# Register-addressed row loads extended to the even windows of layer 1, with byte offsets precomputed on ScalarE and the row work split between the sync and scalar queues

A Trainium2 kernel in raw Bass, reviewed for correctness before it was run.

## The reference

~~~python
import numpy as np
import jax
import jax.numpy as jnp
def _softmax(x, axis=-1):
    return jax.nn.softmax(x, axis=axis)
def _gelu(x):
    return jax.nn.gelu(x, approximate=True)
def _silu(x):
    return jax.nn.silu(x)
def _sigmoid(x):
    return jax.nn.sigmoid(x)
def _layernorm(x, axis=-1, eps=1e-05):
    m = jnp.mean(x, axis=axis, keepdims=True)
    v = jnp.var(x, axis=axis, keepdims=True)
    return (x - m) / jnp.sqrt(v + eps)
def _scatter_add(tgt, idx, src, axis=0):
    return tgt.at[idx].add(src)
def _segment_sum(src, seg, n):
    return jax.ops.segment_sum(src, seg, n)
kernel_name = 'mk_gnn_preln_d2_gnn_r8_53c5c5'
def setup_inputs(seed: int=0):
    np.random.seed(seed)
    _w = jnp.asarray
    def _rec_inputs():
        import jax
        import jax.numpy as jnp
        _gk = jax.random.key(seed)
        x = -0.000202 + 1 * jax.random.normal(jax.random.fold_in(_gk, 1), (12500, 64), jnp.float32)
        _s = jax.random.randint(jax.random.fold_in(_gk, 2), (200000,), 0, 12500, jnp.int32)
        _d = jax.random.randint(jax.random.fold_in(_gk, 3), (200000,), 0, 12500, jnp.int32)
        _loop = jnp.arange(12500, dtype=jnp.int32)
        src = jnp.concatenate([_s, _d, _loop])
        dst = jnp.concatenate([_d, _s, _loop])
        _o = jnp.argsort(dst, stable=True)
        src = src[_o]
        dst = dst[_o]
        edge_type_65 = jax.random.randint(jax.random.fold_in(_gk, 13), (412500,), 0, 65, jnp.int32)
        return (x, src, dst, edge_type_65)
    x, src, dst, edge_type_65 = _rec_inputs()
    def _L0_gnn_setup():
        import jax, jax.numpy as jnp
        import numpy as np
        N_SRC = 12500
        N_DST = 12500
        N_EDGES = 200000
        D = 64
        key = jax.random.key(seed)
        k1, k2, k3 = jax.random.split(key, 3)
        src_emb = jax.random.normal(k1, (N_SRC, D), dtype=jnp.float32)
        edge_src = jax.random.randint(k2, (N_EDGES,), 0, N_SRC, dtype=jnp.int64)
        edge_dst = jax.random.randint(k3, (N_EDGES,), 0, N_DST, dtype=jnp.int64)
        return {'src_emb': src_emb, 'edge_src': edge_src, 'edge_dst': edge_dst, 'n_dst': N_DST}
    _L0_gnn_all = _L0_gnn_setup()
    _L0_gnn_in = {k: v for k, v in _L0_gnn_all.items() if k in ()}
    del _L0_gnn_all
    def _L1_gnn_setup():
        import jax, jax.numpy as jnp
        import numpy as np
        N, E, D, R, L = (6250, 75000, 64, 65, 2)
        def _rgcn_conv(x, src, dst, edge_type, W_r, W_root, b):
            n, d = x.shape
            r = W_r.shape[0]
            seg = dst * r + edge_type
            msg = x[src]
            agg = jax.ops.segment_sum(msg, seg, num_segments=n * r).reshape(n, r, d)
            cnt = jax.ops.segment_sum(jnp.ones((msg.shape[0],), x.dtype), seg, num_segments=n * r).reshape(n, r, 1)
            mean = agg / jnp.maximum(cnt, 1.0)
            out = jnp.einsum('nrd,rdk->nk', mean, W_r)
            return out + x @ W_root + b
        key = jax.random.key(seed)
        ks = jax.random.split(key, 10)
        x = jax.random.normal(ks[0], (N, D), dtype=jnp.float32)
        edge_index = jax.random.randint(ks[1], (2, E), 0, N, dtype=jnp.int64)
        edge_type = jax.random.randint(ks[2], (E,), 0, R, dtype=jnp.int64)
        s = 1.0 / np.sqrt(D)
        W = jax.random.normal(ks[3], (L, R, D, D), dtype=jnp.float32) * s
        root = jax.random.normal(ks[4], (L, D, D), dtype=jnp.float32) * s
        bias = jax.random.normal(ks[5], (L, D), dtype=jnp.float32) * 0.01
        res_W = jax.random.normal(ks[6], (L, D, D), dtype=jnp.float32) * s
        res_b = jax.random.normal(ks[7], (L, D), dtype=jnp.float32) * 0.01
        return {'x': x, 'edge_index': edge_index, 'edge_type': edge_type, 'W': W, 'root': root, 'bias': bias, 'res_W': res_W, 'res_b': res_b}
    _L1_gnn_all = _L1_gnn_setup()
    _L1_gnn_in = {k: v for k, v in _L1_gnn_all.items() if k in ('W', 'root', 'bias', 'res_W', 'res_b')}
    del _L1_gnn_all
    return {'x': x, 'src': src, 'dst': dst, 'edge_type_65': edge_type_65, 'L1_gnn_W': _L1_gnn_in['W'], 'L1_gnn_root': _L1_gnn_in['root'], 'L1_gnn_bias': _L1_gnn_in['bias'], 'L1_gnn_res_W': _L1_gnn_in['res_W'], 'L1_gnn_res_b': _L1_gnn_in['res_b']}
def reference(x, src, dst, edge_type_65, L1_gnn_W, L1_gnn_root, L1_gnn_bias, L1_gnn_res_W, L1_gnn_res_b):
    import jax
    import jax.numpy as jnp
    def _L0_gnn_ref(src_emb, edge_src, edge_dst, n_dst):
        import jax, jax.numpy as jnp
        import numpy as np
        N_SRC = 12500
        N_DST = 12500
        N_EDGES = 200000
        D = 64
        n_src = src_emb.shape[0]
        ones = jnp.ones(edge_src.shape[0], dtype=src_emb.dtype)
        out_deg = jax.ops.segment_sum(ones, edge_src, num_segments=n_src)
        in_deg = jax.ops.segment_sum(ones, edge_dst, num_segments=n_dst)
        src_norm = jnp.clip(out_deg, 1.0) ** (-0.5)
        dst_norm = jnp.clip(in_deg, 1.0) ** (-0.5)
        h_src = src_emb * src_norm[:, None]
        msgs = h_src[edge_src]
        agg = jax.ops.segment_sum(msgs, edge_dst, num_segments=n_dst)
        return agg * dst_norm[:, None]
    def _L1_gnn_ref(x, edge_index, edge_type, W, root, bias, res_W, res_b):
        import jax, jax.numpy as jnp
        import numpy as np
        N, E, D, R, L = (6250, 75000, 64, 65, 2)
        def _rgcn_conv(x, src, dst, edge_type, W_r, W_root, b):
            n, d = x.shape
            r = W_r.shape[0]
            seg = dst * r + edge_type
            msg = x[src]
            agg = jax.ops.segment_sum(msg, seg, num_segments=n * r).reshape(n, r, d)
            cnt = jax.ops.segment_sum(jnp.ones((msg.shape[0],), x.dtype), seg, num_segments=n * r).reshape(n, r, 1)
            mean = agg / jnp.maximum(cnt, 1.0)
            out = jnp.einsum('nrd,rdk->nk', mean, W_r)
            return out + x @ W_root + b
        src, dst = (edge_index[0], edge_index[1])
        h = x
        for l in range(W.shape[0]):
            conv = _rgcn_conv(h, src, dst, edge_type, W[l], root[l], bias[l])
            conv = jax.nn.relu(conv)
            res = jax.nn.relu(h @ res_W[l] + res_b[l])
            h = conv + res
        return h
    edge_index = jnp.stack([src, dst])
    h = jnp.maximum(_layernorm(x, axis=-1), 0.0)
    x = x + _L0_gnn_ref(h, src, dst, 12500)
    h = jnp.maximum(_layernorm(x, axis=-1), 0.0)
    x = x + _L1_gnn_ref(h, edge_index, edge_type_65, L1_gnn_W, L1_gnn_root, L1_gnn_bias, L1_gnn_res_W, L1_gnn_res_b)
    return x
_drawn_inputs = setup_inputs
def setup_inputs(seed=0):
    import zlib
    import numpy as np
    out = dict(_drawn_inputs(seed))
    spreads = {}
    factors = {'L1_gnn_bias': 8.0, 'L1_gnn_res_b': 23.448}
    for name, (base, spread) in spreads.items():
        noise = np.random.default_rng([zlib.crc32(name.encode()), seed]).standard_normal(out[name].shape)
        drawn = base * np.exp(spread * noise) if base else spread * noise
        out[name] = jnp.asarray(drawn.astype(out[name].dtype))
    for name, factor in factors.items():
        out[name] = (out[name] * factor).astype(out[name].dtype)
    return out
~~~

## The kernel before

This version passed the check below.

Parts that the change does not touch are left out, as marked.

~~~python
import concourse.bass as bass
from concourse import mybir
from collections import namedtuple
from contextlib import ExitStack
P = 128
W = P // 2
Turn = namedtuple("Turn", "s m n u v y s_half n_half h_half loads gathers then")
class Chain:
    def __init__(self, eng, sem):
        self.eng, self.sem, self.n, self.base = eng, sem, 0, 0
    def __call__(self, ins, wait_alone=None):
        self.n += 1
        ins.then_inc(self.sem, 1)
        if wait_alone:
            wait_alone(self.eng, self.sem, self.base + self.n)
        else:
            self.eng.wait_ge(self.sem, self.base + self.n)
    def enter(self, i, per):
        self.before, self.per = self.n, per
        self.base, self.n = i * per + self.before, 0
    def leave(self, rounds):
        assert self.n == self.per, (self.n, self.per)
        self.base, self.n = 0, self.before + rounds * self.per
def left_of(N):
    return P - N % P if W // 2 < N % P <= P - W // 2 else P // 2
def column_of(t, T, left):
    return (2 * t + 1) * P // (2 * T) + left - W // 2
def gnn_kernel(nc, N, E, R, D, x, src, dst, etype, rel_W, root, bias, res_W, res_b,
               tile_base, iota_row, part_col, ident_in, step_diff, out):
    f32, bf16, i32 = mybir.dt.float32, mybir.dt.bfloat16, mybir.dt.int32
    ALU, ACT, AX = mybir.AluOpType, mybir.ActivationFunctionType, mybir.AxisListType
    NB = -(-N // P)
    S = NB
    LEFT = left_of(N)
    OFF = P + LEFT
    TAILS = (S,) if LEFT + N % P == P else (S, S + 1)
    NBK = TAILS[-1] + 1
    T = -(-E // (P * S))
    J = 3
    ROOM = (J, 2 * J, 2 * J)
    K = T // J
    SIGNS = 4
    ET = S * T
    FULL = E // P
    REST = E - FULL * P
    CH = -(-(ET + 2 * T) // P)
    ETP = CH * P
    RUN = P + 1
    RX = R + 2
    YW = RX * D
    BANK = 512
    YC = -(-YW // BANK)
    SG = 3
    YG = -(-YC // SG)
    EPS = 1e-5
    KR = K + 2
    KS = K - 3
    ROW_LAYER = 2
    ROW_K = K - 1
    ROW_BATCH = 16
    ROW_HALF = P // 2
    BODY = (1, 0, 1, 1, 1, 1, 0, 1, 1, 1)
    BG, BH = sum(BODY), len(BODY)
    BODIES = (NBK - 5) // (BG + BH)
    LEAVE = NBK - 3 - BODIES * (BG + BH)
    LAST = LEAVE // 2 - (1 - LEAVE // 2 % 2)
    Q = 1 + BODIES * BG + LAST
    NH = NBK - 1 - Q
    ALONE = NH - 1 - BODIES * BH - LAST
    ND = P // 2
    CC = 8
    CHUNKS = ND // CC
    FILLS = 2 * CHUNKS
    FC = CC // 2
    NEAR = 4
    NE = NBK + NBK % 2
    BY_DVE = ((1, 1),)
    DVE_EVICTS = len(BY_DVE) * CHUNKS
    ACT_EVICTS = 2 * FILLS - DVE_EVICTS
    GB = 4
    GROUPS = -(-NH // GB)
    FAR_SRC = 1 << 14
    assert T == J * K and S % 2 == 0 and NBK * P * RX < 1 << 24
    assert FC * NBK <= BANK and N + OFF < FAR_SRC and Q % 2 == 0 and ALONE in range(4)
    HP_WORDS = NBK * 3 * D // 2
    XTRA = max(2 * GB * P, HP_WORDS + Q * T - 3 * ETP)
    HP0 = 3 * ETP + XTRA - HP_WORDS
    PAIR_BLOCKS = -(-2 * (HP_WORDS - ETP) // (3 * D))
    assert LAST > 1 and PAIR_BLOCKS < NBK
    CELLS = (FULL + (1 if REST else 0) + 1) * P
    ctx = ExitStack()
    with ctx:
        def sb(name, shape, dt):
            return ctx.enter_context(nc.sbuf_tensor(name, shape, dt))
        def pb(name):
            return ctx.enter_context(nc.psum_tensor(name, [P, BANK], f32))
        def sem(name):
            return ctx.enter_context(nc.semaphore(name))
        h0_table = nc.dram_tensor("h0_table", [NBK * P, D], f32, kind="Internal").ap()
        y_table = [nc.dram_tensor(f"y_table{l}", [NBK * P * RX, D], f32, kind="Internal").ap()
                   for l in range(2)]
        key_row = nc.dram_tensor("key_row", [1 + ETP, P], f32, kind="Internal").ap()
        w1_table = nc.dram_tensor("w1_table", [D, YW], f32, kind="Internal").ap()
        dump = nc.dram_tensor("dump", [P, 2, 16], f32, kind="Internal").ap()
# ... lines 105 to 177 left out
        QB = -(-NBK // 4)
        block_parts = [(b, min(b + QB, NBK)) for b in range(0, NBK, QB)]
        PARTS = len(block_parts)
# ... lines 181 to 211 left out
        LO_WORDS, HI_WORDS = CC * P // 2, CC * NE // 2
# ... lines 213 to 230 left out
        RC, OC = J * K * (D + 1), J * K * W
        odd_home = (w_raw[:, :], w_scr, w_scr)
        assert RC + OC <= YW
        def rows_of(l, u):
            if u == 0 or ROOM[l] == J:
                return rows
            return odd_home[l][:, 0:RC].rearrange("p (j k d) -> p j k d", j=J, k=K)
        def onehot_of(l, u):
            if u == 0 or ROOM[l] == J:
                return onehot
            return odd_home[l][:, RC:RC + OC].rearrange("p (j k n) -> p j k n", j=J, k=K)
        def idx_of(l, u, j):
            return idx_st[:, u * J + j, :]
        row_idx = [extra[0:1, u * P:(u + 1) * P] for u in range(2)]
        def pool_tiles(l, j, tiles):
            return [k for k in range(tiles) if not (l == ROW_LAYER and j == 0 and k == ROW_K)]
        def load_row_idx(eng, pair, u):
            at = (pair * 2 + u) * T + ROW_K
            eng.dma_start(row_idx[u].rearrange("p (e a) -> p e a", a=1),
                          col_table[1:2, :, bass.ds(at, 1)], allow_slow_non_contiguous=True)\
               .then_inc(row_idx_loaded[u], 16)
        def load_rows(eng, which, l, u, r0, n):
            for c0 in range(r0, r0 + n, ROW_BATCH):
                _, values = nc.values_load_multi_w_load_instructions(
                    row_idx[u][:, c0:c0 + ROW_BATCH], engines=[which], min_val=0, max_val=NBK * P * RX - 1,
                    skip_runtime_bounds_check_because="sources are clamped to the table, types lie below R")
                for r, value in enumerate(values, c0):
                    eng.dma_start(rows_of(l, u)[r:r + 1, 0, ROW_K, 0:D], y_table[l - 1][bass.ds(value, 1), :])\
                       .then_inc(rows_landed[u], 16)
        g_at = [0]
        def g_buf(n):
            g_at[0] += n
            return flat(onehot)[:, g_at[0] - n:g_at[0]]
        g_eq, g_dup, g_below, g_target_b = (g_buf(P) for _ in range(4))
        g_rows, g_old, g_new, g_block = (g_buf(D + 1) for _ in range(4))
        g_target, g_rank, g_cnt = (g_buf(1) for _ in range(3))
        g_edge, g_idx = g_buf(3).bitcast(i32), g_buf(3).bitcast(i32)
        TILES = FULL + (1 if REST else 0)
        BEYOND = 1 << 23
        FAR = 1 << 22
        sums_table = [None] + [nc.dram_tensor(f"sums_table{l}", [NBK * P, D + 1], f32, kind="Internal").ap()
                               for l in range(3)]
        cells_of = {name: nc.dram_tensor(f"{name}_cells", [CELLS], i32, kind="Internal").ap()
                    for name in ("src", "dst")}
        slot_table = nc.dram_tensor("slot_table", [GROUPS * GB * P, 2 * D], i32, kind="Internal").ap()
        col_table = nc.dram_tensor("col_table", [2, P, ETP], i32, kind="Internal").ap()
        pair_table = nc.dram_tensor("pair_table", [NB * P * R, 1], f32, kind="Internal").ap()
        sums_ps = [pb(f"sums_ps{i}") for i in range(2)]
        y_ps = [pb(f"y_ps{i}") for i in range(2)]
        t_ps = ctx.enter_context(nc.psum_tensor("t_ps", [P, 2 * BANK], bf16))
# ... lines 281 to 345 left out
        h0_saved = sem("h0_saved")
        w_loaded = [sem(f"w_loaded{l}") for l in range(2)]
        b_loaded = [sem(f"b_loaded{l}") for l in range(2)]
        w_ready = [sem(f"w_ready{l}") for l in range(2)]
        w1_saved = sem("w1_saved")
        pair_free = sem("pair_free")
        passed = sem("passed")
        out_saved = sem("out_saved")
        gathered = [[[sem(f"gathered{l}{u}{j}") for j in range(J)] for u in range(2)] for l in range(3)]
        rows_landed = [sem(f"rows_landed{u}") for u in range(2)]
        row_idx_loaded = [sem(f"row_idx_loaded{u}") for u in range(2)]
        idx_staged = [sem(f"idx_staged{l}") for l in range(3)]
        onehot_ready = [sem(f"onehot_ready{l}") for l in range(3)]
        agg_done = [sem(f"agg_done{l}") for l in range(3)]
        sums_read = [sem(f"sums_read{l}") for l in range(3)]
        block_done = [sem(f"block_done{l}") for l in range(3)]
        block_read = [sem(f"block_read{l}") for l in range(3)]
        h_ready = [sem(f"h_ready{l}") for l in range(3)]
        hT_done = [sem(f"hT_done{l}") for l in range(2)]
        hT_ready = [sem(f"hT_ready{l}") for l in range(2)]
# ... lines 366 to 373 left out
        N_CONST = 5
        LACK = [max(0, min(K, (S - 1) * T + (j + 1) * K - TILES)) for j in range(J)]
        HEAD = P - OFF % P
        XF = (N - HEAD) // P
        XR = N - HEAD - XF * P
        EVAC = 4
        TG = -(-CH // EVAC)
# ... lines 381 to 385 left out
        Y_AFTER = ((), (0, 1), range(2, YG))
# ... lines 387 to 398 left out
        FIRST = turns_from(0, 0, 0, (1,), BODY[0] if BODIES else 1)[0]
        LEAVING = turns_from(0, 1 + BODIES * BG, 1 + BODIES * BH, (1,) + (0,) * ALONE + (1,) * (LAST - 1), 0)
        def spread_root_at(n):
            return 2 * n + 2
        def wait_alone(eng, sem, value):
            eng.wait_ge(sem, value)
            eng.sem_inc(passed, 1)
        @block.sync
        def _(sp):
# ... lines 408 to 422 left out
            def load_column(name, of, ahead):
# ... lines 424 to 428 left out
                sp.dma_start(v[:, 0:c0, :], of[ahead:ahead + c0 * P * P].rearrange("(c p e) -> p c e", p=P, e=P))\
                  .then_inc(loaded[name], 16)
                sp.dma_start(v[0:r0, c0, :], of[ahead + c0 * P * P:ahead + full * P].rearrange("(p e) -> p e", e=P))\
                  .then_inc(loaded[name], 16)
                sp.dma_start(v[r0:r0 + 1, c0, 0:rest], of[ahead + full * P:E].rearrange("(p e) -> p e", p=1))\
                  .then_inc(loaded[name], 16)
            sp.wait_ge(fill, 7)
            load_column("src", src, 0)
            for to, of in ((iota_f, iota_row), (pcol, part_col), (tbase, tile_base), (ident, ident_in),
                           (diff, step_diff)):
                sp.dma_start(to if to is diff else to[:, :], of).then_inc(loaded["consts"], 16)
            load_column("dst", dst, 0)
            load_column("next", dst, 1)
            load_column("run", dst, RUN)
            load_column("type", etype, 0)
            sp.dma_start(x_sb[:, 2:XF + 2, :], x[HEAD:HEAD + XF * P, :].rearrange("(b p) d -> p b d", p=P))\
              .then_inc(loaded["x"], 16)
            sp.dma_start(x_sb[P - HEAD:P, 1, :], x[0:HEAD, :]).then_inc(loaded["x"], 16)
            if XR:
                sp.dma_start(x_sb[0:XR, XF + 2, :], x[HEAD + XF * P:N, :]).then_inc(loaded["x"], 16)
            for name, of in (("src", src), ("dst", dst)):
                to = cells_of[name]
# ... lines 451 to 463 left out
            def save_slots(g):
                n = min(GB, NH - g * GB)
                sp.wait_ge(slots_landed[g % 2], 32 * (sum(min(GB, NH - k * GB) for k in range(g % 2, g + 1, 2))))
                sp.dma_start(slot_table[g * GB * P:(g * GB + n) * P, :].rearrange("(k p) c -> p k c", p=P),
                             slots_of[:, g % 2, 0:n, :, :].rearrange("p k a d -> p k (a d)")).then_inc(slots_saved[g % 2], 16)
# ... lines 469 to 478 left out
            def load_slots(m, v):
                sp.dma_start(slots_in[:, v, :, :].rearrange("p a d -> p (a d)"),
                             slot_table[bass.ds(m * P, P), :]).then_inc(slots_loaded[v], 16)
            def load_rr(l, s, par):
                sp.dma_start(rr[:, par, :], y_rows[l - 1][bass.ds(s * P, P), R * D:YW])\
                  .then_inc(rr_loaded[l][par], 16)
            def save_y(l, s, u, parts=range(YG), at=None):
                at = s if at is None else at
                for g in parts:
                    slot = (YG * u + g) % 2
                    wait_alone(sp, y_read[l], s * YC + min(g * SG + SG, YC) + 1)
                    sp.dma_start(y_rows[l][bass.ds(at * P, P), g * SG * BANK:g * SG * BANK + group_cols(g)],
                                 ystage[:, slot, 0:group_cols(g)]).then_inc(y_saved[l][slot], 16)
            def all_y_saved(l):
                n = YG * NBK
                for slot in range(2):
                    sp.wait_ge(y_saved[l][slot], 16 * ((n + 1 - slot) // 2 + 1))
            sp.wait_ge(flag_ready, 1)
            in_windows = sp.value_load(flag[0:1, 0:1], min_val=0, max_val=1)
            with sp.If(in_windows == 1):
# ... lines 499 to 504 left out
                for slot in range(2):
                    sp.dma_start(dump[:, slot, :], ystage[:, slot, 0:16]).then_inc(y_saved[0][slot], 16)
                for v in range(2):
                    sp.wait_ge(slots_saved[v], (GROUPS + 1 - v) // 2 * 16)
# ... lines 509 to 515 left out
                def last_turn(now):
# ... lines 517 to 526 left out
                    sp.wait_ge(applied, NH)
                    sp.dma_start(key_col.bitcast(i32), col_table[0]).then_inc(cols_back, 16)
                def sp_turn(now):
                    if not isinstance(now.m, int) or now.m + 2 < NH:
# ... lines 531 to 546 left out
                for l in (1, 2):
                    if l < 2:
                        for slot in range(2):
                            sp.dma_start(dump[:, slot, :], ystage[:, slot, 0:16]).then_inc(y_saved[l][slot], 16)
                    if l >= 1:
                        all_y_saved(l - 1)
                        if l == 1:
                            load_biases(1)
                        sp.dma_start(rr[:, 0, :], y_rows[l - 1][0:P, R * D:YW]).then_inc(rr_loaded[l][0], 16)
                    if l == 1:
                        sp.wait_ge(w_ready[1], 1)
                        load_keys(J - 1, J - 1)
                    if l == ROW_LAYER:
                        wait_alone(sp, agg_done[l], 1)
                        load_row_idx(sp, 0, 0)
                        wait_alone(sp, row_idx_loaded[0], 16)
                        load_rows(sp, mybir.EngineType.SP, l, 0, 0, P)
                    def sp_step(i, u, more):
                        s = i * 2 + u
                        def next_keys(j):
                            sp.wait_ge(key_used, s * J + j + 1)
                            load_keys(s * J + J + j, j)
                        def next_rows(n):
                            if more:
                                load_rows(sp, mybir.EngineType.SP, l, 0, u * ROW_HALF + n * ROW_BATCH, ROW_BATCH)
                        if more and u == 0:
                            load_row_idx(sp, i + 1, 0)
                        if l == 1:
                            next_keys(0)
                            next_keys(1)
                        sp.wait_ge(h_ready[l], s + 1)
                        load_rr(l, s + 1, 1 - u)
                        if more and u == 0:
                            wait_alone(sp, agg_done[l], s * J + 2 * J + 1)
                            wait_alone(sp, row_idx_loaded[0], i * 16 + 32)
                        next_rows(0)
                        if l < 2:
                            save_y(l, s, u, (0,))
                        next_rows(1)
                        if l < 2:
                            save_y(l, s, u, (1,))
                        next_rows(2)
                        if l == 1:
                            next_keys(2)
                        if l < 2:
                            save_y(l, s, u, (YG - 1,))
                        next_rows(3)
                    with sp.Fori(0, S // 2 - 1) as i:
                        for u in range(2):
                            sp_step(i, u, l == ROW_LAYER)
                    for u in range(2):
                        sp_step(S // 2 - 1, u, False)
                    if l >= 1 and len(TAILS) == 2:
                        sp.wait_ge(h_ready[l], S + 1)
                        load_rr(l, S + 1, (S + 1) % 2)
                    if l < 2:
                        for s in TAILS:
                            save_y(l, s, s % 2)
            with sp.Else():
# ... lines 606 to 615 left out
                for kind in range(4):
# ... lines 617 to 631 left out
                    if l < 2:
                        for slot in range(2):
                            sp.dma_start(dump[:, slot, :], ystage[:, slot, 0:16])\
                              .then_inc(y_saved[l][slot], 16)
                    if l >= 1:
                        sp.dma_start(rr[:, 0, :], y_rows[l - 1][0:P, R * D:YW]).then_inc(rr_loaded[l][0], 16)
# ... lines 638 to 673 left out
        def _(pool):
            c0 = FULL // P * P
            for name, value in (("src", NBK * P - OFF), ("dst", -1), ("type", -1), ("next", 1 << 20),
                                ("run", 1 << 20)):
                pool.memset(raw[name][:, (c0 - P if name == "run" else c0):ETP], value).then_inc(fill, 1)
            for b0, b1 in ((0, 2), (XF + 2, NBK)) if XR else ((0, 1), (1, 2)):
                pool.memset(x_sb[:, b0:b1, :].rearrange("p b d -> p (b d)"), 0.0).then_inc(fill, 1)
# ... lines 681 to 702 left out
            def gather_heads(g):
                for k in range(members(g)):
                    b = Q + 1 + g * GB + k
                    pool.indirect_dma_start(
                        out=rows_at[:, g % 2, k, :], out_offset=None,
                        in_=cells_of["dst"].rearrange("(r c) -> r c", c=P),
                        in_offset=bass.IndirectOffsetOnAxis(ap=tau[:, b:b + 1], axis=0)).then_inc(row_landed[g % 2], 16)
            def find_starts(g):
                n = members(g)
# ... lines 712 to 752 left out
            pool.wait_ge(hist_done, ET // K + 4)
            pool.memset(flat(rows), 1.0).then_inc(rows_centred, 1)
            pool.wait_ge(rows_centred, 1)
            pool.wait_ge(flag_ready, 1)
            in_windows = pool.value_load(flag[0:1, 0:1], min_val=0, max_val=1)
            with pool.If(in_windows == 1):
                for l in range(3):
                    table = h0_table if l == 0 else y_table[l - 1]
                    if l == 0:
                        pool.wait_ge(h0_saved, H0_SAVED)
                    else:
                        n = YG * NBK
                        for slot in range(2):
                            pool.wait_ge(y_saved[l - 1][slot], 16 * ((n + 1 - slot) // 2 + 1))
                    def gather_group(s, u, j, tiles):
                        q = s * J + j
                        wait_alone(pool, idx_staged[l], q + 1)
                        wait_alone(pool, agg_done[l], q + 1)
                        for k in pool_tiles(l, j, tiles):
                            pool.indirect_dma_start(
                                out=rows_of(l, u)[:, j, k, 0:D], out_offset=None, in_=table,
                                in_offset=bass.IndirectOffsetOnAxis(ap=idx_of(l, u, j)[:, k:k + 1], axis=0))\
                                .then_inc(gathered[l][u][j], 16)
                    with pool.Fori(0, S // 2 - 1 if l else Q // 2) as i:
                        for u in range(2):
                            for j in range(J):
                                gather_group(i * 2 + u, u, j, K)
                    if l == 0:
# ... lines 781 to 784 left out
            with pool.Else():
                for kind in range(4):
# ... lines 787 to 812 left out
                    if kind >= 2:
                        for slot in range(2):
                            pool.wait_ge(y_saved[kind - 2][slot], 16 * ((YG * NBK + 1 - slot) // 2 + 1))
                    with pool.Fori(0, FULL) as t:
                        add_tile(t)
# ... lines 818 to 820 left out
        def _(act):
            def root_of(n, dst_ap, src_ap, **more):
                act.wait_ge(sq_in, n)
                nc.scalar.activation(dst_ap, src_ap, ACT.Sqrt, **more).then_inc(sq_out, 1)
            def turn(a, to):
                for g in range(TG):
# ... lines 827 to 834 left out
            act.wait_ge(heads_summed, 1)
            nc.scalar.activation(head_cnt, sums_ps[0][:, 0:NBK], ACT.Copy).then_inc(heads_copied, 1)
            act.wait_ge(heads_summed, 2)
            nc.scalar.activation(head_sum[0:NBK, :], sums_ps[1][0:NBK, 0:P], ACT.Copy).then_inc(heads_copied, 1)
            act.wait_ge(heads_summed, 3)
            nc.scalar.activation(tau, sums_ps[0][:, 0:NBK], ACT.Copy).then_inc(tau_ready, 1)
            nc.scalar.activation(tau_base, sums_ps[0][:, 0:NBK], ACT.Copy, scale=float(P)).then_inc(tau_ready, 1)
            for n, (b0, b1) in enumerate(block_parts):
                act.wait_ge(xc_ready, n + 1)
# ... lines 844 to 859 left out
            def stage(l, s, u, j):
                q0 = s * T + j * K
                idx = pair_i if l else src_i
                of = idx[:, q0:q0 + K] if isinstance(s, int) else idx[:, bass.ds(q0, K)]
                nc.scalar.activation(idx_of(l, u, j), of, ACT.Copy).then_inc(idx_staged[l], 1)
            def read_sums(l, s, par):
                act.wait_ge(agg_done[l], s * J + ROOM[l])
                act.wait_ge(block_done[l], s + 1)
                nc.scalar.activation(agg_t[0:D + 1, par, :], sums_ps[par][0:D + 1, 0:2 * P], ACT.Copy)\
                  .then_inc(sums_read[l], 1)
            def copy_hT(l, s, v=0, turned=t_ps[:, 0:2 * P]):
                act.wait_ge(hT_done[l], s + 1 + 1)
                nc.scalar.activation(hT[:, v, :, :].rearrange("p a n -> p (a n)"), turned, ACT.Copy)\
                  .then_inc(hT_ready[l], 1)
            def emit_y(l, s, u, i, parts=range(YG), copied=False):
                for g in parts:
                    if g == 0 and not copied:
                        copy_hT(l, s)
                    n = YG * u + g
                    act.wait_ge(y_saved[l][n % 2], (i * YG + n // 2 + 1) * 16)
                    for c in range(g * SG, min(g * SG + SG, YC)):
                        act.wait_ge(y_done[l], s * YC + c + 1)
                        o = (c - g * SG) * BANK
                        nc.scalar.activation(ystage[:, n % 2, o:o + y_cols(c)],
                                             y_ps[c % 2][:, 0:y_cols(c)], ACT.Copy).then_inc(y_read[l], 1)
            act.wait_ge(flag_ready, 1)
            in_windows = act.value_load(flag[0:1, 0:1], min_val=0, max_val=1)
            with act.If(in_windows == 1):
# ... lines 888 to 895 left out
                def spread_root(n):
                    root_of(n, col[:, 2:3], mv[:, 1:2], bias=eps[:, :])
                act.wait_ge(agg_done[0], J)
                for j in range(J):
                    stage(0, 0, 0, j)
                nc.scalar.activation(tick[:, 0:1], eps[:, :], ACT.Copy).then_inc(sums_read[0], 1)
                nc.scalar.activation(col[:, 3:4], eps[:, :], ACT.Copy).then_inc(y_read[0], 1)
                turn(2, key_col)
                turn(3, pair_i)
# ... lines 905 to 956 left out
                for l in (1, 2):
                    ahead = ROOM[l] // J
                    act.wait_ge(agg_done[l], J)
                    for s in range(ahead):
                        for j in range(J):
                            stage(l, s, s, j)
                    nc.scalar.activation(tick[:, l:l + 1], eps[:, :], ACT.Copy).then_inc(sums_read[l], 1)
                    if l < 2:
                        nc.scalar.activation(col[:, 3:4], eps[:, :], ACT.Copy).then_inc(y_read[l], 1)
                    if l == ROW_LAYER:
                        for slot in range(2):
                            n = YG * NBK
                            act.wait_ge(y_saved[l - 1][slot], 16 * ((n + 1 - slot) // 2 + 1))
                        load_row_idx(act, 0, 1)
                        wait_alone(act, row_idx_loaded[1], 16)
                        load_rows(act, mybir.EngineType.Activation, l, 1, 0, ROW_HALF)
                    def act_step(i, u, last=False):
                        s = i * 2 + u
                        more = not isinstance(s, int) or s + ahead < S
                        ready = [False]
                        def next_rows(n):
                            if l == ROW_LAYER and (more or u == 0):
                                if u and not ready[0]:
                                    ready[0] = True
                                    wait_alone(act, row_idx_loaded[1], i * 16 + 32)
                                load_rows(act, mybir.EngineType.Activation, l, 1,
                                          (1 - u) * ROW_HALF + n * ROW_BATCH, ROW_BATCH)
                        def stage_ahead(j):
                            if more:
                                act.wait_ge(agg_done[l], s * J + j + 1 + ROOM[l])
                                stage(l, s + ahead, (u + ahead) % 2, j)
                        read_sums(l, s, 1 - u)
                        stage_ahead(0)
                        next_rows(0)
                        stage_ahead(1)
                        for n, g in enumerate(Y_AFTER[1], 1):
                            if l < 2:
                                emit_y(l, s, u, i, (g,))
                            next_rows(n)
                        stage_ahead(2)
                        if last:
                            read_sums(l, S, 1)
                        if l < 2:
                            emit_y(l, s, u, i, Y_AFTER[2])
                        next_rows(3)
                        if l == ROW_LAYER and u == 0 and more:
                            load_row_idx(act, i + 1, 1)
                        if last and l < 2:
                            for s in TAILS:
                                emit_y(l, s, s % 2, S // 2)
                    with act.Fori(0, S // 2 - 1) as i:
                        for u in range(2):
                            act_step(i, u)
                    for u in range(2):
                        act_step(S // 2 - 1, u, u == 1)
            with act.Else():
                for l in range(2):
                    nc.scalar.activation(col[:, 3:4], eps[:, :], ACT.Copy).then_inc(y_read[l], 1)
                    def finish_act(s, u, i):
                        if l == 0:
# ... lines 1017 to 1025 left out
        def _(pe):
            pe.wait_ge(loaded["consts"], 16 * N_CONST)
            pe.wait_ge(fill, 15)
            pe.wait_ge(ident_ready, 1)
# ... lines 1030 to 1074 left out
            pe.wait_ge(signs_read, 1)
            nc.tensor.matmul(deg_ps[:, 0:NBK], diff, signs_sb, start=False, stop=True).then_inc(hist_done, 1)
            pe.wait_ge(over_ready, 1)
            nc.tensor.matmul(block_ps[0:1, 0:NH], ones_col[:, :], over[:, :], start=True, stop=True)\
# ... lines 1079 to 1085 left out
            def transform_chunk(l, s, c, v=0):
# ... lines 1087 to 1097 left out
                ins.then_inc(y_done[l], 1)
            def transform(l, s, parts=range(YG)):
                if 0 in parts:
                    turn_h(l, s)
# ... lines 1102 to 1118 left out
            with pe.If(in_windows == 1):
# ... lines 1120 to 1163 left out
                def apply_part(m, b0, b1):
# ... lines 1165 to 1170 left out
                    if b1 == NBK:
                        ins.then_inc(applied, 1)
                def apply_with_y(m, ys, more, tiles_of=None):
                    parts, at = len(ys) * YC, 0
                    pe.wait_ge(hist_by_act, m * ACT_EVICTS + act_evicts(FILLS - 2))
# ... lines 1176 to 1190 left out
                THIRDS = [(0, 4), (4, 8), (8, K)] if K > 8 else [(0, 1), (1, 2), (2, K)]
# ... lines 1192 to 1240 left out
                for l in (1, 2):
                    width = D
                    clear_sums(1, D + 1, stop=True).then_inc(agg_done[l], ROOM[l])
                    nc.tensor.transpose(t_ps[:, 0:P], ident_b[:, :], ident_b[:, :]).then_inc(block_done[l], 1)
                    if l < 2:
# ... lines 1246 to 1248 left out
                    def sum_step(i, u, last=False):
                        s = i * 2 + u
                        for j in range(J):
                            q = s * J + j
                            tiles = K - LACK[j] if last else K
                            if j == 0:
                                pe.wait_ge(sums_read[l], s + 1)
                                clear_sums(u, D + 1)
                            ends = last and j == J - 1
                            if l < 2 and j and not ends:
                                transform(l, s, Y_AFTER[j - 1][1:])
                            pe.wait_ge(onehot_ready[l], q + 1)
                            by_pool = len(pool_tiles(l, j, K))
                            pe.wait_ge(gathered[l][u][j], i * (16 * by_pool) + 16 * len(pool_tiles(l, j, tiles)))
                            for k in range(tiles):
                                if l == ROW_LAYER and j == 0 and k == ROW_K:
                                    pe.wait_ge(rows_landed[u], i * (16 * P) + 16 * P)
                                c = column_of(j * K + k, T, LEFT)
                                ins = nc.tensor.matmul(sums_ps[u][0:width, c:c + W], rows_of(l, u)[:, j, k, 0:width],
                                                       onehot_of(l, u)[:, j, k, :], start=False, stop=False)
                            if j == J - 1:
                                ins = clear_sums(u, D + 1, start=False, stop=True)
                            ins.then_inc(agg_done[l], 1)
                            if j == 0:
                                turn_block(l, s, u)
                            if ends:
# ... lines 1275 to 1289 left out
            with pe.Else():
                for kind in range(4):
                    cols = D + 1 if kind else 1
                    def add_tile(t):
# ... lines 1294 to 1298 left out
                        nc.tensor.matmul(sums_ps[1][:, 0:cols], g_eq, g_rows[:, D + 1 - cols:D + 1],
                                         start=True, stop=True).then_inc(g_summed, 1)
                    with pe.Fori(0, FULL) as t:
                        add_tile(t)
# ... lines 1303 to 1315 left out
        def _(dve):
            V = nc.vector
            step = Chain(dve, dve_step)
            dve.wait_ge(loaded["consts"], 16 * N_CONST)
            step(V.tensor_copy(iota[:, :], iota_f[:, :]))
            step(V.tensor_copy(iota_ps.bitcast(f32), iota[:, 0:P].bitcast(f32)))
            V.tensor_copy(ident_b[:, :], ident[:, :]).then_inc(ident_ready, 1)
            dve.wait_ge(loaded["src"], 48)
            V.tensor_scalar(f_src, raw["src"], float(OFF), None, ALU.add).then_inc(f_ready["src"], 1)
            dve.wait_ge(loaded["dst"], 48)
            V.tensor_tensor(f_rel.rearrange("p (c e) -> p c e", e=P), raw["dst"].rearrange("p (c e) -> p c e", e=P),
                            tbase[:, :].unsqueeze(2).to_broadcast([P, CH, P]), ALU.subtract)\
             .then_inc(f_ready["rel"], 1)
            dve.wait_ge(tr_read, TG)
            step(V.tensor_single_scalar(src_bits, src_i[:, :], P - 1, ALU.bitwise_and))
            dve.wait_ge(loaded["next"], 48)
            step(V.tensor_tensor(ordered, raw["next"], raw["dst"], ALU.is_ge))
            step(V.tensor_scalar(lo_half.rearrange("p (q a) -> p q a", a=SIGNS),
                                 src_bits[:, 0:ET].rearrange("p (q k) -> p q k", k=K)[:, :, K - SIGNS:K],
                                 0.5, None, ALU.add))
            dve.wait_ge(loaded["run"], 48)
            dve.wait_ge(fill, 15)
            step(V.tensor_tensor(run_short, raw["run"], raw["dst"], ALU.is_gt))
# ... lines 1339 to 1359 left out
            V.tensor_copy(col[:, 0:1], eps[:, :]).then_inc(halves_ready, 1)
            dve.wait_ge(loaded["type"], 48)
            V.scalar_tensor_tensor(f_key, raw["dst"], float(R), raw["type"], ALU.mult, ALU.add).then_inc(f_ready["key"], 1)
            step(V.tensor_scalar(f_src, f_src, float(NBK * P - 1), float(RX), ALU.min, ALU.mult))
            dve.wait_ge(f_ready["key"], 1)
            V.tensor_tensor(f_pair, f_src, raw["type"], ALU.add).then_inc(f_ready["pair"], 1)
            dve.wait_ge(f_ready["pair"], 1)
            dve.wait_ge(loaded["x"], 48 if XR else 32)
# ... lines 1368 to 1732 left out
_NAMES = ["x", "src", "dst", "edge_type_65", "L1_gnn_W", "L1_gnn_root", "L1_gnn_bias", "L1_gnn_res_W",
          "L1_gnn_res_b"]
def layout(N, E):
# ... lines 1736 to 1742 left out
    return {
        "tile_base": np.ascontiguousarray(base.reshape(ch, P).T.astype(np.float32)),
        "iota_row": np.tile(np.arange(2 * P, dtype=np.float32), (P, 1)),
# ... lines 1746 to 1749 left out
def kernel(**inputs):
# ... lines 1751 to 1756 left out
    N, D = inputs["x"].shape
    E = inputs["src"].shape[0]
    for name, a in [(n, inputs[n]) for n in _NAMES] + list(layout(N, E).items()):
        a = _np.ascontiguousarray(a)
        arrays[f"in_{name}"] = a
        args.append(nc.dram_tensor(f"in_{name}", a.shape, _mybir.dt.from_np(a.dtype), kind="ExternalInput").ap())
    args.append(nc.dram_tensor("out_0", (N, D), _mybir.dt.float32, kind="ExternalOutput").ap())
# ... lines 1764 to 1767 left out
~~~

## The change

In layers 1 and 2 the Pool queue gathers every edge tile by indirect DMA, except one tile per window of layer 2, which the sync and scalar queues fetch row by row from register addresses. The change gives layer 1's even windows the same relief: sync fetches rows 0–63 and scalar rows 64–127 of tile `ROW_K`. It also removes the per-row address multiply, because ScalarE scales the loaded indices by 256 once into `row_at` and each DMA slices a byte view of the y table. The sync engine's per-step row batches are merged from four to two, and `row_placed` orders the scaled indices against their readers.

~~~diff
--- before.py
+++ after.py
@@ -26,9 +26,9 @@
 def column_of(t, T, left):
     return (2 * t + 1) * P // (2 * T) + left - W // 2
 def gnn_kernel(nc, N, E, R, D, x, src, dst, etype, rel_W, root, bias, res_W, res_b,
                tile_base, iota_row, part_col, ident_in, step_diff, out):
-    f32, bf16, i32 = mybir.dt.float32, mybir.dt.bfloat16, mybir.dt.int32
+    f32, bf16, i32, u8 = mybir.dt.float32, mybir.dt.bfloat16, mybir.dt.int32, mybir.dt.uint8
     ALU, ACT, AX = mybir.AluOpType, mybir.ActivationFunctionType, mybir.AxisListType
     NB = -(-N // P)
     S = NB
     LEFT = left_of(N)
@@ -56,10 +56,12 @@
     KR = K + 2
     KS = K - 3
     ROW_LAYER = 2
     ROW_K = K - 1
+    ROW_BYTES = 4 * D
     ROW_BATCH = 16
     ROW_HALF = P // 2
+    ACT_ROWS = 32
     BODY = (1, 0, 1, 1, 1, 1, 0, 1, 1, 1)
     BG, BH = sum(BODY), len(BODY)
     BODIES = (NBK - 5) // (BG + BH)
     LEAVE = NBK - 3 - BODIES * (BG + BH)
@@ -240,24 +242,34 @@
                 return onehot
             return odd_home[l][:, RC:RC + OC].rearrange("p (j k n) -> p j k n", j=J, k=K)
         def idx_of(l, u, j):
             return idx_st[:, u * J + j, :]
-        row_idx = [extra[0:1, u * P:(u + 1) * P] for u in range(2)]
-        def pool_tiles(l, j, tiles):
-            return [k for k in range(tiles) if not (l == ROW_LAYER and j == 0 and k == ROW_K)]
-        def load_row_idx(eng, pair, u):
-            at = (pair * 2 + u) * T + ROW_K
-            eng.dma_start(row_idx[u].rearrange("p (e a) -> p e a", a=1),
+        row_idx = [extra[0:1, n * P:(n + 1) * P] for n in range(2)]
+        row_at = [extra[0:1, (2 + n) * P:(3 + n) * P] for n in range(2)]
+        y_bytes = [t.rearrange("(o n) d -> o (n d)", o=1).bitcast(u8) for t in y_table]
+        def by_rows(l, u):
+            return l == ROW_LAYER or l == 1 and u == 0
+        def pool_tiles(l, u, j, tiles):
+            return [k for k in range(tiles) if not (by_rows(l, u) and j == 0 and k == ROW_K)]
+        def load_row_idx(eng, n, pair, u, k=ROW_K):
+            at = (pair * 2 + u) * T + k
+            eng.dma_start(row_idx[n].rearrange("p (e a) -> p e a", a=1),
                           col_table[1:2, :, bass.ds(at, 1)], allow_slow_non_contiguous=True)\
-               .then_inc(row_idx_loaded[u], 16)
-        def load_rows(eng, which, l, u, r0, n):
-            for c0 in range(r0, r0 + n, ROW_BATCH):
+               .then_inc(row_idx_loaded[n], 16)
+        def place_rows(n, loaded):
+            wait_alone(nc.scalar, row_idx_loaded[n], loaded * 16)
+            nc.scalar.activation(row_at[n], row_idx[n], ACT.Copy, scale=float(ROW_BYTES))\
+              .then_inc(row_placed[n], 1)
+        def load_rows(eng, which, l, n, r0, rows, k=ROW_K):
+            u = min(n, 1)
+            for c0 in range(r0, r0 + rows, ROW_BATCH):
                 _, values = nc.values_load_multi_w_load_instructions(
-                    row_idx[u][:, c0:c0 + ROW_BATCH], engines=[which], min_val=0, max_val=NBK * P * RX - 1,
+                    row_at[n][:, c0:c0 + ROW_BATCH], engines=[which], min_val=0,
+                    max_val=(NBK * P * RX - 1) * ROW_BYTES,
                     skip_runtime_bounds_check_because="sources are clamped to the table, types lie below R")
                 for r, value in enumerate(values, c0):
-                    eng.dma_start(rows_of(l, u)[r:r + 1, 0, ROW_K, 0:D], y_table[l - 1][bass.ds(value, 1), :])\
-                       .then_inc(rows_landed[u], 16)
+                    eng.dma_start(rows_of(l, u)[r:r + 1, 0, k, 0:D].bitcast(u8),
+                                  y_bytes[l - 1][:, bass.ds(value, ROW_BYTES)]).then_inc(rows_landed[l][n], 16)
         g_at = [0]
         def g_buf(n):
             g_at[0] += n
             return flat(onehot)[:, g_at[0] - n:g_at[0]]
@@ -351,10 +363,11 @@
         pair_free = sem("pair_free")
         passed = sem("passed")
         out_saved = sem("out_saved")
         gathered = [[[sem(f"gathered{l}{u}{j}") for j in range(J)] for u in range(2)] for l in range(3)]
-        rows_landed = [sem(f"rows_landed{u}") for u in range(2)]
-        row_idx_loaded = [sem(f"row_idx_loaded{u}") for u in range(2)]
+        rows_landed = [None] + [[sem(f"rows_landed{l}{n}") for n in range(l)] for l in (1, 2)]
+        row_idx_loaded = [sem(f"row_idx_loaded{n}") for n in range(2)]
+        row_placed = [sem(f"row_placed{n}") for n in range(2)]
         idx_staged = [sem(f"idx_staged{l}") for l in range(3)]
         onehot_ready = [sem(f"onehot_ready{l}") for l in range(3)]
         agg_done = [sem(f"agg_done{l}") for l in range(3)]
         sums_read = [sem(f"sums_read{l}") for l in range(3)]
@@ -555,46 +568,43 @@
                         sp.dma_start(rr[:, 0, :], y_rows[l - 1][0:P, R * D:YW]).then_inc(rr_loaded[l][0], 16)
                     if l == 1:
                         sp.wait_ge(w_ready[1], 1)
                         load_keys(J - 1, J - 1)
-                    if l == ROW_LAYER:
-                        wait_alone(sp, agg_done[l], 1)
-                        load_row_idx(sp, 0, 0)
-                        wait_alone(sp, row_idx_loaded[0], 16)
-                        load_rows(sp, mybir.EngineType.SP, l, 0, 0, P)
+                    loads = (l - 1) * (S // 2) + 1
+                    per_step = 32 if l == 1 else ROW_HALF
+                    wait_alone(sp, agg_done[l], 1)
+                    load_row_idx(sp, 0, 0, 0)
+                    wait_alone(sp, row_placed[0], loads)
+                    load_rows(sp, mybir.EngineType.SP, l, 0, 0, 2 * per_step)
                     def sp_step(i, u, more):
                         s = i * 2 + u
                         def next_keys(j):
                             sp.wait_ge(key_used, s * J + j + 1)
                             load_keys(s * J + J + j, j)
                         def next_rows(n):
                             if more:
-                                load_rows(sp, mybir.EngineType.SP, l, 0, u * ROW_HALF + n * ROW_BATCH, ROW_BATCH)
+                                load_rows(sp, mybir.EngineType.SP, l, 0, u * per_step + n * (per_step // 2), per_step // 2)
                         if more and u == 0:
-                            load_row_idx(sp, i + 1, 0)
+                            load_row_idx(sp, 0, i + 1, 0)
                         if l == 1:
                             next_keys(0)
                             next_keys(1)
                         sp.wait_ge(h_ready[l], s + 1)
                         load_rr(l, s + 1, 1 - u)
                         if more and u == 0:
                             wait_alone(sp, agg_done[l], s * J + 2 * J + 1)
-                            wait_alone(sp, row_idx_loaded[0], i * 16 + 32)
+                            wait_alone(sp, row_placed[0], i + loads + 1)
                         next_rows(0)
                         if l < 2:
-                            save_y(l, s, u, (0,))
+                            save_y(l, s, u, range(YG - 1))
+                        if l == 1:
+                            next_keys(2)
                         next_rows(1)
                         if l < 2:
-                            save_y(l, s, u, (1,))
-                        next_rows(2)
-                        if l == 1:
-                            next_keys(2)
-                        if l < 2:
                             save_y(l, s, u, (YG - 1,))
-                        next_rows(3)
                     with sp.Fori(0, S // 2 - 1) as i:
                         for u in range(2):
-                            sp_step(i, u, l == ROW_LAYER)
+                            sp_step(i, u, True)
                     for u in range(2):
                         sp_step(S // 2 - 1, u, False)
                     if l >= 1 and len(TAILS) == 2:
                         sp.wait_ge(h_ready[l], S + 1)
@@ -767,9 +777,9 @@
                     def gather_group(s, u, j, tiles):
                         q = s * J + j
                         wait_alone(pool, idx_staged[l], q + 1)
                         wait_alone(pool, agg_done[l], q + 1)
-                        for k in pool_tiles(l, j, tiles):
+                        for k in pool_tiles(l, u, j, tiles):
                             pool.indirect_dma_start(
                                 out=rows_of(l, u)[:, j, k, 0:D], out_offset=None, in_=table,
                                 in_offset=bass.IndirectOffsetOnAxis(ap=idx_of(l, u, j)[:, k:k + 1], axis=0))\
                                 .then_inc(gathered[l][u][j], 16)
@@ -962,46 +972,64 @@
                             stage(l, s, s, j)
                     nc.scalar.activation(tick[:, l:l + 1], eps[:, :], ACT.Copy).then_inc(sums_read[l], 1)
                     if l < 2:
                         nc.scalar.activation(col[:, 3:4], eps[:, :], ACT.Copy).then_inc(y_read[l], 1)
+                    loads = (l - 1) * (S // 2) + 1
+                    place_rows(0, loads)
+                    if l == 1:
+                        for slot in range(2):
+                            n = YG * NBK
+                            act.wait_ge(y_saved[l - 1][slot], 16 * ((n + 1 - slot) // 2 + 1))
+                        wait_alone(act, row_placed[0], loads)
+                        load_rows(act, mybir.EngineType.Activation, l, 0, P - 2 * ACT_ROWS, 2 * ACT_ROWS)
                     if l == ROW_LAYER:
                         for slot in range(2):
                             n = YG * NBK
                             act.wait_ge(y_saved[l - 1][slot], 16 * ((n + 1 - slot) // 2 + 1))
-                        load_row_idx(act, 0, 1)
-                        wait_alone(act, row_idx_loaded[1], 16)
+                        load_row_idx(act, 1, 0, 1)
+                        place_rows(1, 1)
+                        wait_alone(act, row_placed[1], 1)
                         load_rows(act, mybir.EngineType.Activation, l, 1, 0, ROW_HALF)
                     def act_step(i, u, last=False):
                         s = i * 2 + u
                         more = not isinstance(s, int) or s + ahead < S
-                        ready = [False]
                         def next_rows(n):
                             if l == ROW_LAYER and (more or u == 0):
-                                if u and not ready[0]:
-                                    ready[0] = True
-                                    wait_alone(act, row_idx_loaded[1], i * 16 + 32)
                                 load_rows(act, mybir.EngineType.Activation, l, 1,
                                           (1 - u) * ROW_HALF + n * ROW_BATCH, ROW_BATCH)
+                        def shared_rows(n):
+                            if l == 1 and more:
+                                load_rows(act, mybir.EngineType.Activation, l, 0,
+                                          P - 2 * ACT_ROWS + u * ACT_ROWS + n * ROW_BATCH, ROW_BATCH)
                         def stage_ahead(j):
                             if more:
                                 act.wait_ge(agg_done[l], s * J + j + 1 + ROOM[l])
                                 stage(l, s + ahead, (u + ahead) % 2, j)
                         read_sums(l, s, 1 - u)
+                        if u == 0 and more:
+                            place_rows(0, i + loads + 1)
+                            if l == ROW_LAYER:
+                                load_row_idx(act, 1, i + 1, 1)
+                            else:
+                                wait_alone(act, row_placed[0], i + loads + 1)
                         stage_ahead(0)
                         next_rows(0)
+                        shared_rows(0)
                         stage_ahead(1)
                         for n, g in enumerate(Y_AFTER[1], 1):
                             if l < 2:
                                 emit_y(l, s, u, i, (g,))
                             next_rows(n)
+                        shared_rows(1)
                         stage_ahead(2)
                         if last:
                             read_sums(l, S, 1)
                         if l < 2:
                             emit_y(l, s, u, i, Y_AFTER[2])
                         next_rows(3)
                         if l == ROW_LAYER and u == 0 and more:
-                            load_row_idx(act, i + 1, 1)
+                            place_rows(1, i + 2)
+                            wait_alone(act, row_placed[1], i + 2)
                         if last and l < 2:
                             for s in TAILS:
                                 emit_y(l, s, s % 2, S // 2)
                     with act.Fori(0, S // 2 - 1) as i:
@@ -1257,13 +1285,13 @@
                             ends = last and j == J - 1
                             if l < 2 and j and not ends:
                                 transform(l, s, Y_AFTER[j - 1][1:])
                             pe.wait_ge(onehot_ready[l], q + 1)
-                            by_pool = len(pool_tiles(l, j, K))
-                            pe.wait_ge(gathered[l][u][j], i * (16 * by_pool) + 16 * len(pool_tiles(l, j, tiles)))
+                            by_pool = len(pool_tiles(l, u, j, K))
+                            pe.wait_ge(gathered[l][u][j], i * (16 * by_pool) + 16 * len(pool_tiles(l, u, j, tiles)))
                             for k in range(tiles):
-                                if l == ROW_LAYER and j == 0 and k == ROW_K:
-                                    pe.wait_ge(rows_landed[u], i * (16 * P) + 16 * P)
+                                if by_rows(l, u) and j == 0 and k == ROW_K:
+                                    pe.wait_ge(rows_landed[l][u], i * (16 * P) + 16 * P)
                                 c = column_of(j * K + k, T, LEFT)
                                 ins = nc.tensor.matmul(sums_ps[u][0:width, c:c + W], rows_of(l, u)[:, j, k, 0:width],
                                                        onehot_of(l, u)[:, j, k, :], start=False, stop=False)
                             if j == J - 1:
~~~

## The check

The check is the build for the chip, then a run in the instruction-level simulator with its race detector on. The run must end, and the outputs must be finite and agree with the reference within bounds. The ways it can end:

A. it passes
B. a data race: two accesses to the same memory (SBUF, PSUM or DRAM) that nothing orders, a PSUM bank conflict among them
C. a semaphore race: a wait that different increments can meet, or an increment or clear that is not ordered with a wait and can change what the wait sees
D. deadlock or hang: instructions wait on each other for ever, whether the build finds the cycle, the simulator stops, or the run times out
E. NaN or inf turns up in an output or on the way
F. wrong values: finite, but they differ from the reference by more than the check allows
G. a read of memory that was never written or still holds another tile's data, or an access out of bounds
H. the build refuses the kernel: no space, an operand or instruction that the hardware rules do not allow, or a check of the builder such as low-precision accumulation
I. the chip stops the program with an error

## The review, before the run

Sizes: S=98, T=33, J=3, K=11, NBK=99, RX=67, so S//2=49 and the sync and scalar loops of layers 1 and 2 each make 48 trips plus a peeled pair. `ahead` is 2 in both layers.

**Index chain, slot 0.** SP issues one `load_row_idx(sp, 0, ...)` before the loop and one per trip.
- That is 49 loads in layer 1, so `loads` = 50 in layer 2 is right.
- In trip i, ACT waits for `(i + loads + 1) * 16`. SP waits for `row_placed[0]` at `i + loads + 1`. Both match.
- ACT's `more` is false at s=96 (96+2<98 fails), which agrees with SP's `False` in the peeled pair.
- Slot 1 exists only in layer 2: loads, places and waits go 1, then `i + 2`. This is consistent.

**Reuse of `row_idx` and `row_at`.**
- The DMA that overwrites `row_idx[0]` follows SP's wait on `row_placed[0]` from the previous trip.
- ACT overwrites `row_at[0]` only after the new index DMA has landed. SP issued that DMA after its last register loads from the old contents.
- ACT's own reads of `row_at` precede its overwrite in program order.
- Across the layer boundary the same chain holds (49, then 50).

**Rows buffer.** SP refills after `wait_alone(sp, agg_done[l], s * J + 2 * J + 1)`, which is 3s+7. With PE's opening increment of 6, that means j=0 of window s is finished. ACT's `shared_rows(0)` follows `stage_ahead(0)`, whose wait is also 3s+7. Scalar row loads relied on this same wait before the change. The first fill is behind `agg_done[1]`, raised after PE leaves layer 0, and behind all of `y_saved[0]` on both queues.

**`rows_landed`.** Layer 1 has 64 rows from each queue, 128×16=2048 per pair, against PE's `i * (16 * P) + 16 * P`. Both queues raise one semaphore. No increment for pair i+1 can occur before PE has consumed pair i, so only the complete set can meet the wait. Separate semaphores per layer keep the peak at 100,352, as before.

**Coverage.** Layer 1: SP covers `u*32 + n*16`, ACT covers `64 + u*32 + n*16`, for 128 distinct rows. Layer 2 SP: `u*64 + n*32`, two batches each, also 128.

**Pool count.** `pool_tiles(l, u, j, tiles)` gives 10 for layer 1 u=0 j=0, 11 for u=1. Pool and PE use the same function.

**Deadlock.** ACT in window 2i waits for SP's index load, the first instruction of SP's matching step. SP must first finish window 2i−1, needing its h and, in layer 1, its y reads and keys. ACT's earlier step and its `read_sums`, both before `place_rows`, already cover these. SP then waits for PE's j=0, which needs neither this step's saves nor its key loads. The new save order still has groups 0 and 1, keys 2, group 2. At the layer 1 start, SP sits behind `w_ready[1]`, while ACT has already staged indices and raised `sums_read` and `y_read`.

**Numerics and bounds.** Indices stay below 849,024, under 2^24. As the Trainium skill's ScalarE page states, the activation computes in fp32; multiplying by 256 is a power-of-two scale and therefore exact. The largest offset is 217,349,888. Adding 256 gives exactly the 217,350,144 bytes of the table, and it fits in int32. Both DMA sides are u8, so no cast is requested on a hardware queue.

**Least trust.** Slot 0's part of `extra[0:1, 0:512]` is now live throughout layer 1, and the definition of `extra` is among the omitted lines. XTRA is 1024, so it fits. Its size matches a layer 0 preparation buffer, and `HP_WORDS` suggests it shares space with layer 0's operand; PE would have finished with that before `agg_done[1]`. A layer 1 user among the hidden lines would be a race. The next doubts are size-changing `bitcast(u8)` on a DRAM view and register pressure in the larger layer 1 bodies. The kernel already makes size-changing bitcasts on chip, and layer 2 already loaded batches of 16 registers.

Chances: A 0.78, B 0.07, C 0.03, D 0.04, E 0.01, F 0.02, G 0.01, H 0.03, I 0.01.

Forecast: A.

## The result

The version passed the check. It also gave the right result on a Trainium2 chip.

## Why

The version passed the check and gave the right result on a chip. The reasons below come from the code. No run with a part left out is shown, so every slip named here is not run.

**Index slots.** SP fills `row_idx[0]` once before each layer's loop and once per trip, which is 49 loads for 49 window pairs. Layer 1 ends with `row_idx_loaded[0]` at 784 and `row_placed[0]` at 49. `loads = (l - 1) * (S // 2) + 1` therefore gives 50 for layer 2, and both SP's wait and `place_rows(0, loads)` ask for the next event. Starting again at 1 would let SP pass on layer 1's count and read old offsets.

**Reuse of `row_at[0]`.** SP reads the offsets for pair i+1 during trip i, and issues the next `load_row_idx` only at the head of trip i+1. ScalarE overwrites `row_at[0]` only after that load has landed, in `wait_alone(nc.scalar, row_idx_loaded[n], loaded * 16)`. The load therefore serves as the signal that SP has finished reading. ScalarE's own register reads come earlier in its own program. In layer 1 they follow `wait_alone(act, row_placed[0], i + loads + 1)`, because a register load of what an activation of the same engine wrote still needs a completion wait or an explicit drain. Without that line ScalarE could fetch stale offsets.

**Rows buffer.** Layer 1's even tile is refilled from two queues while PE works on later tiles. SP waits for `agg_done[l]` at `s * J + 2 * J + 1`, which is 3s+7. ScalarE reaches the same number through `stage_ahead(0)`, since `s * J + j + 1 + ROOM[l]` is also 3s+7 at j=0. PE opens the layer with 6 increments, so 3s+7 means that group 0 of window s has been multiplied. Moving `shared_rows(0)` above `stage_ahead(0)` would have removed that wait from in front of ScalarE's first batch.

**Landing count.** Per pair, SP brings rows 0–63 and ScalarE rows 64–127, so 128 × 16 = 2048 increments meet PE's `i * (16 * P) + 16 * P`. Two queues on one semaphore are harmless here because PE waits for the whole set and no row of pair i+1 is requested before pair i's tile is consumed. The Trainium skill's DMA page warns that increments of transfers in flight together can fill a shared count early; here the refill wait closes that.

**Pool and PE counts.** Both use `pool_tiles(l, u, j, tiles)`. For layer 1, u=0, j=0 it gives 10 tiles, and 11 for u=1. Had PE kept 11 for the even window, it would have waited for 176 where Pool gives 160 in the first trip.

**Progress.** In window 2i, SP issues the index load first. ScalarE then scales it, straight after `read_sums` and before it waits for PE's group 0. SP needs that result only later, before its row loads. PE's group 0 of that window uses rows requested in the previous trip, or before the loop, so no cycle closes through these waits. SP's preceding step waits for `h_ready` and, in layer 1, for y reads that ScalarE's preceding step has raised and for `key_used`; the lines that raise `h_ready` and `key_used` are omitted.

**Numbers.** The bound on an index is 849,023, and the bound on an offset is 217,349,888. The scale of 256 is a power of two, so the fp32 product is exact, and the last 256-byte slice ends at the table's end. Both DMA sides are viewed as `u8`, so no cast is asked for.

**Not settled.** The definition of `extra` and its other users are in omitted lines. The pass reports no conflict there but does not show why. Neither does it show which side of `in_windows` ran; the changed code lies on the `If` side. The effect on speed is not shown.

## On a chip

DMA engines finish independently, so the arrival order of 128 small DMAs from two queues on one semaphore can differ on silicon from the simulated run. The Trainium skill's DMA page says that only the full count shows the data has landed, and the code waits for exactly that. The reported chip run was right, though how many runs were made is not shown.

## The review in hindsight

The forecast was right. The deciding step was the pairing of the refill waits with the landing count: "No increment for pair i+1 can occur before PE has consumed pair i, so only the complete set can meet the wait." That rests on 3s+7 holding on both queues, and the review worked it out for SP and for ScalarE separately. The count of 49 loads, carried into layer 2 as 50, closed the likeliest off-by-one.

One step was weaker than it reads. "XTRA is 1024, so it fits" takes the width of `extra` to be `XTRA`, though its definition is among the omitted lines, as the review itself says. The review gave that place the least trust, and the pass bears the assumption out without proving it.

## What to carry to other kernels

When a second queue takes over part of a buffer's refill, check three things for each queue by itself: the wait that frees the buffer, the rows it covers, and its share of the consumer's total. Where the queues share a DMA semaphore, check that the consumer waits for the whole set and that no later set can start before that set is consumed. When work moves from one producer to another, look for one function that feeds both the issuing loop and the waiting count. Where a semaphore is kept across layers without being cleared, check that the next layer's waits carry the earlier layer's total.
